# A change to a kernel

A Trainium2 kernel in raw Bass. Each change is traced through the code before it is run; then its result is given, and at the end why.

## The inputs

The reference program's inputs, by name, type and shape:

~~~text
x: float32 [8, 256, 128]
ctx_1024: float32 [8, 256, 128]
g_xattn: float32 [1]
g_ffn: float32 [1]
L0_xattn_Wq: float32 [128, 128]
L0_xattn_bq: float32 [128]
L0_xattn_Wk: float32 [128, 128]
L0_xattn_bk: float32 [128]
L0_xattn_Wv: float32 [128, 128]
L0_xattn_bv: float32 [128]
L0_xattn_Wo: float32 [128, 128]
L0_xattn_bo: float32 [128]
L0_ffn_wg: float32 [128, 8]
L0_ffn_W: float32 [8, 128, 128]
L0_ffn_b: float32 [8, 128]
~~~

## The kernel

This version passes the check below. Parts that the changes do not touch are left out, as marked.

~~~python
from contextlib import ExitStack
import concourse.bass as bass
from concourse import mybir
ALU = mybir.AluOpType
ACT = mybir.ActivationFunctionType
AX = mybir.AxisListType
F32 = mybir.dt.float32
BF16 = mybir.dt.bfloat16
P = 128
NB = 8
SEQ = 256
D = 128
# ... lines 13 to 16 left out
HALF = PAIRS // 2
EXPERTS = 8
CAPACITY = NB * SEQ // EXPERTS
SLOTS = 6
# ... lines 21 to 28 left out
DMA = 16
def build(nc, x, ctx_in, g_xattn, g_ffn, Wq, bq, Wk, bk, Wv, bv, Wo, bo, wg, W, b_exp, out):
    es = ExitStack()
    with es:
        def sb(name, shape, dt=F32):
            return es.enter_context(nc.sbuf_tensor(name, shape, dt))
# ... lines 35 to 38 left out
        q_scr = [nc.dram_tensor(f"q_scr{i}", (SLOTS, P, SEQ), BF16, kind="Internal").ap() for i in range(2)]
        k_scr = [nc.dram_tensor(f"k_scr{i}", (SLOTS, P, SEQ), BF16, kind="Internal").ap() for i in range(2)]
        ident = sb("ident", [P, P])
        identb = sb("identb", [P, P], BF16)
        before = sb("before", [P, P], BF16)
        ones = sb("ones", [P, P], BF16)
        rank = sb("rank", [P, TILES, EXPERTS])
        minus_half = sb("minus_half", [P, TILES])
# ... lines 47 to 63 left out
        xin = [sb(f"xin{i}", [P, TILES, D]) for i in range(2)]
        cin = [sb(f"cin{i}", [P, TILES, D]) for i in range(2)]
        xres = [sb(f"xres{i}", [P, TILES, D]) for i in range(2)]
        stat1 = sb("stat1", [P, TILES, 6])
        mv1 = sb("mv1", [P, TILES, 2])
        var1 = sb("var1", [P, TILES])
        rstd1 = sb("rstd1", [P, TILES])
# ... lines 71 to 73 left out
        parts = sb("parts", [P, 3, 2, SEQ], BF16)
        rest = sb("rest", [P, 2, SEQ])
        qz = [sb(f"qz{i}", [P, 2, 2, HALF, SEQ], BF16) for i in range(2)]
# ... lines 77 to 119 left out
        x_in, c_in = [sem("x_in0"), sem("x_in1")], [sem("c_in0"), sem("c_in1")]
        xr_in = sem("xr_in")
        split_out = sem("split_out")
        stack_in = [sem("stack_in0"), sem("stack_in1")]
        max_in = [sem("max_in0"), sem("max_in1")]
        stored = sem("stored")
        var1_ready, rstd1_ready, xn_ready = sem("var1_ready"), sem("rstd1_ready"), sem("xn_ready")
        frontT_mm, frontT_ready = sem("frontT_mm"), sem("frontT_ready")
        qk_mm, qk_ready = sem("qk_mm"), sem("qk_ready")
        part1_ready, rest_ready = sem("part1_ready"), sem("rest_ready")
        part2_ready, part3_ready = sem("part2_ready"), sem("part3_ready")
        v_mm, v_ready = sem("v_mm"), sem("v_ready")
        peak_mm, peak_read = sem("peak_mm"), sem("peak_read")
        hi_ready, mneg_ready = sem("hi_ready"), sem("mneg_ready")
        mT_mm, mT_ready = sem("mT_mm"), sem("mT_ready")
# ... lines 135 to 147 left out
        stat1_done, mv1_done = sem("stat1_done"), sem("mv1_done")
        stat2_done, mv2_done = sem("stat2_done"), sem("mv2_done")
        lmax_done, score_done, smax_done = sem("lmax_done"), sem("score_done"), sem("smax_done")
        lsum_done, lrec_done, counts_done = sem("lsum_done"), sem("lrec_done"), sem("counts_done")
        tail = sem("tail")
        wqk_in, wvo_in, we_in, small_in = sem("wqk_in"), sem("wvo_in"), sem("we_in"), sem("small_in")
        bias_in = sem("bias_in")
        ident_ready, const_ready, cleared, framed = sem("ident_ready"), sem("const_ready"), sem("cleared"), sem("framed")
        drawn = sem("drawn")
        wT_mm, wT_ready, weT_mm, weT_ready, tg_ready, gbo_ready = (
            sem("wT_mm"), sem("wT_ready"), sem("weT_mm"), sem("weT_ready"), sem("tg_ready"), sem("gbo_ready"))
        def wait(eng, s, batch, k=1, per=1, unit=1):
            if isinstance(batch, int):
                count = min(batch * per + k, NB * per)
                if count > 0:
                    eng.wait_ge(s, count * unit)
            else:
# ... lines 165 to 172 stand in the diff
            return ap[:, bass.ds(tile, TILES), :]
        def tile_of(eng, batch):
            return batch * TILES if isinstance(batch, int) else eng.snap(batch * TILES)
        def steps(eng, step):
            for n in range(-2, 2):
                step(n, n % 2, n // 2)
            with eng.Fori(1, NB // 2 - 1) as two:
                step(two * 2, 0, two)
                step(two * 2 + 1, 1, two)
            for n in range(NB - 2, NB + 2):
                step(n, n % 2, n // 2)
        block = es.enter_context(nc.Block())
        @block.sync
        def _(sp):
            x_rows = x.rearrange("b (t p) d -> p (b t) d", p=P)
            c_rows = ctx_in.rearrange("b (t p) d -> p (b t) d", p=P)
            def load_first():
                sp.dma_start(xin[0][:], rows(x_rows, 0)).then_inc(x_in[0], DMA)
                sp.dma_start(cin[0][:], rows(c_rows, 0)).then_inc(c_in[0], DMA)
                for col, vector in ((bq_col, bq), (bk_col, bk)):
                    sp.dma_start(col[:], vector.rearrange("(p r d) -> r d p", r=2, d=HD),
                                 allow_slow_non_contiguous=True).then_inc(bias_in, DMA)
                sp.dma_start(xin[1][:], rows(x_rows, TILES)).then_inc(x_in[1], DMA)
                sp.dma_start(cin[1][:], rows(c_rows, TILES)).then_inc(c_in[1], DMA)
                sp.dma_start(w_raw[:, 2], Wv).then_inc(wvo_in, DMA)
                sp.dma_start(w_raw[:, 3], Wo).then_inc(wvo_in, DMA)
                sp.dma_start(we_raw[:], W.rearrange("e f h -> f e h")).then_inc(we_in, DMA)
                sp.dma_start(gates[:, 0:1], g_xattn.unsqueeze(0).broadcast_to([P, 1])).then_inc(small_in, DMA)
                sp.dma_start(gates[:, 1:2], g_ffn.unsqueeze(0).broadcast_to([P, 1])).then_inc(small_in, DMA)
                sp.dma_start(bv_row[:], bv.unsqueeze(0).broadcast_to([P, D])).then_inc(small_in, DMA)
                sp.dma_start(bo_row[:], bo.unsqueeze(0).broadcast_to([P, D])).then_inc(small_in, DMA)
                sp.dma_start(wg_sb[:], wg).then_inc(small_in, DMA)
                sp.dma_start(be_sb[:], b_exp).then_inc(small_in, DMA)
            def load_stack(batch, par, half):
# ... lines 207 to 233 stand in the diff
                    wait(sp, x2_ready, n - 2)
# ... lines 235 to 254 stand in the diff
            o_rows = out.rearrange("b (t p) d -> p (b t) d", p=P)
            nc.gpsimd.memset(ident[:], 0.0).then_inc(drawn, 1)
            pool.wait_ge(drawn, 1)
            nc.gpsimd.affine_select(out=ident[:], in_=ident[:], compare_op=ALU.not_equal, fill=1.0, base=0,
                                    pattern=[[-1, P]], channel_multiplier=1).then_inc(ident_ready, 1)
            nc.gpsimd.memset(minus_half[:], -0.5).then_inc(ident_ready, 1)
            for i in range(2):
                nc.gpsimd.memset(kst[i][:], 1.0).then_inc(cleared, 1)
            nc.gpsimd.memset(ones[:], 1.0).then_inc(drawn, 1)
            pool.wait_ge(ident_ready, 2)
            nc.gpsimd.tensor_copy(identb[:], ident[:]).then_inc(const_ready, 1)
            pool.wait_ge(drawn, 2)
            nc.gpsimd.affine_select(out=before[:], in_=ones[:], compare_op=ALU.is_gt, fill=0.0, base=0,
# ... lines 268 to 273 stand in the diff
                nc.gpsimd.tensor_tensor(rest[:], qk[:], parts[:, 0], ALU.subtract).then_inc(rest_ready, 1)
                wait(pool, part2_ready, batch)
                wait(pool, split_out, batch - 1, 6, 6, DMA)
                nc.gpsimd.tensor_tensor(parts[:, 2], rest[:], parts[:, 1], ALU.subtract).then_inc(part3_ready, 1)
            def fold(batch, r):
                t, half = r // 2, r % 2
                wait(pool, scaled_ready, batch, r + 1, 4)
                nc.gpsimd.tensor_tensor(fold2[:], scaled[t][:, 4 * half:4 * half + 2],
                                        scaled[t][:, 4 * half + 2:4 * half + 4], ALU.add).then_inc(folded, 1)
                wait(pool, folded, batch, 2 * r + 1, 8)
                nc.gpsimd.tensor_tensor(fold1[:], fold2[:, 0], fold2[:, 1], ALU.add).then_inc(folded, 1)
                wait(pool, folded, batch, 2 * r + 2, 8)
                if half == 0:
                    wait(pool, base_ready, batch)
                    nc.gpsimd.tensor_tensor(first_sum[:, t], fold1[:], base[:, t], ALU.add).then_inc(first_half, 1)
                else:
                    wait(pool, first_half, batch, t + 1, TILES)
                    nc.gpsimd.tensor_tensor(rows(res[:], batch * TILES)[:, t], fold1[:], first_sum[:, t],
                                            ALU.add).then_inc(res_ready, 1)
# ... lines 293 to 301 stand in the diff
                        pool.wait_ge(gbo_ready, 1)
# ... lines 303 to 310 stand in the diff
                if live(n - 2):
                    for r in range(2 if isinstance(n, int) and n == NB + 1 else 4):
                        fold(n - 2, r)
                    wait(pool, res_ready, n - 2, 2, 2)
                    pool.dma_start(rows(o_rows, expert_tile), rows(res[:], expert_tile)).then_inc(stored, DMA)
            steps(pool, step)
            pool.wait_ge(stored, NB * DMA)
        @block.scalar
        def _(act):
            act.dma_start(w_raw[:, 0], Wq).then_inc(wqk_in, DMA)
            act.dma_start(w_raw[:, 1], Wk).then_inc(wqk_in, DMA)
            act.wait_ge(ident_ready, 1)
            nc.scalar.activation(warm[:], ident[:, 0:1], ACT.Exp)
            act.wait_ge(wT_mm, 2)
            nc.scalar.copy(wqT[:], front_ps[:, 0:D].rearrange("z (p r d) -> z r d p", r=2, d=HD)).then_inc(wT_ready, 1)
            nc.scalar.copy(wkT[:], front_ps[:, D:2 * D].rearrange("z (p r d) -> z r d p", r=2, d=HD)).then_inc(wT_ready, 1)
            act.wait_ge(bias_in, 2 * DMA)
# ... lines 328 to 336 left out
            def copy_max(batch, half):
                wait(act, mT_mm, batch, half + 1, 2)
                wait(act, max_in[half], batch - 1, 1, 1, DMA)
                nc.scalar.copy(mT[half][:], front_b[0:4 * HALF, 0:SEQ]).then_inc(mT_ready, 1)
            def copy_front(batch, par):
                wait(act, frontT_mm, batch)
                nc.scalar.copy(frontT[par][:], front_ps[:]).then_inc(frontT_ready, 1)
            def copy_qk(batch):
                wait(act, qk_mm, batch)
                wait(act, rest_ready, batch - 1)
                for t, bias in ((0, bq_col), (1, bk_col)):
                    last = nc.scalar.activation(qk[:, t], front_ps[:, t * SEQ:(t + 1) * SEQ], ACT.Identity,
                                                bias=bias[:, 0:1])
                last.then_inc(qk_ready, 1)
                first_part(batch)
            def first_part(batch):
                wait(act, qk_ready, batch)
                wait(act, split_out, batch - 1, 6, 6, DMA)
                nc.scalar.copy(parts[:, 0], qk[:]).then_inc(part1_ready, 1)
            def scale(batch, r):
                t, first = r // 2, 4 * (r % 2)
                wait(act, y_mm, batch, r + 1, 4)
                if isinstance(batch, int):
                    wait(act, folded, batch - 1, 2 * r + 1, 8)
                for i in range(4):
                    last = nc.scalar.activation(scaled[t][:, first + i], y_bank(batch, r)[:, i * D:(i + 1) * D], ACT.Copy,
                                                scale=share[:, t, first + i:first + i + 1])
# ... lines 364 to 369 stand in the diff
                for s in range(UNITS):
                    if live(n):
                        wait(act, st_mm, n, s + 1, UNITS)
                        wait(act, pv_mm, n - 1, s // 4 + 1, 4)
                        nc.scalar.activation(probs[:, s], st_ps[s % 2][:], ACT.Exp,
                                             scale=SCALE).then_inc(exp_ready, 1)
                    if s == 2 and live(n):
                        copy_max(n, 1)
                    if s == 1 and live(n - 1):
                        wait(act, pv_mm, n - 1, 4, 4)
                        wait(act, oT_mm, n - 2)
                        nc.scalar.copy(o_sb[:], o_ps[:]).then_inc(o_ready, 1)
# ... lines 382 to 394 stand in the diff
                            scale(n - 2, r)
                    if s == 9 and live(n + 1):
                        copy_max(n + 1, 0)
                    if s == 11 and live(n - 1):
                        wait(act, x2T_mm, n - 1)
                        nc.scalar.copy(x2T[nxt][:], post_ps[:, 0:SEQ]).then_inc(x2T_ready, 1)
                    if s == 15 and live(n - 1):
                        wait(act, lsub_ready, n - 1)
                        nc.scalar.activation(lexp[:], lsub[:], ACT.Exp).then_inc(lexp_ready, 1)
                if isinstance(n, int) and n == -2:
                    late_setup()
            steps(act, step)
        @block.vector
        def _(dve):
            def peak(batch, s):
                half, p, r = s // 8, (s % 8) // 2, s % 2
# ... lines 411 to 413 left out
            def split_max(batch, half):
                src = negmax[:, half].rearrange("z t r p -> z t (r p)")
                wait(dve, peak_read, batch, 8 * (half + 1), UNITS)
                nc.vector.tensor_copy(mneg[:, half, :, 0, :], src).then_inc(hi_ready, 1)
                wait(dve, hi_ready, batch, half + 1, 2)
                nc.vector.tensor_tensor(mneg[:, half, :, 1, :], src, mneg[:, half, :, 0, :],
                                        ALU.subtract).then_inc(mneg_ready, 1)
            def statistics(src, stat, stat_done):
                for t in range(TILES):
                    last = nc.vector.bn_stats(stat[:, t], src[:, t])
                last.then_inc(stat_done, 1)
            def variance(batch, stat, mv, var, mv_done, var_ready):
                for t in range(TILES):
                    last = nc.vector.bn_aggr(mv[:, t], stat[:, t])
                last.then_inc(mv_done, 1)
                wait(dve, mv_done, batch)
                nc.vector.tensor_scalar(var[:], mv[:, :, 1], EPS, None, ALU.add).then_inc(var_ready, 1)
            def norm(dst, src, mv, rstd, ready):
                for t in range(TILES):
                    last = nc.vector.tensor_scalar(dst[:, t], src[:, t], mv[:, t, 0:1], rstd[:, t:t + 1],
                                                   ALU.subtract, ALU.mult)
                last.then_inc(ready, 1)
            def front_norm(batch, par):
                wait(dve, rstd1_ready, batch)
                wait(dve, frontT_mm, batch - 1)
                norm(xn, xin[par], mv1, rstd1, xn_ready)
            def second_part(batch):
                wait(dve, rest_ready, batch)
                nc.vector.tensor_copy(parts[:, 1], rest[:]).then_inc(part2_ready, 1)
            def place_v(batch, par):
                wait(dve, v_mm, batch)
                wait(dve, pv_mm, batch - 2, 4, 4)
                if isinstance(batch, int) and batch == 0:
                    dve.wait_ge(small_in, 6 * DMA)
                for t in range(TILES):
                    dst = vaug[par][:, t].rearrange("z (p r) c -> z p (r c)", r=2)
                    for r in range(2):
                        last = nc.vector.tensor_tensor(
                            dst[:, :, r * (32 + HD):r * (32 + HD) + HD],
                            front_ps[:, t * D:(t + 1) * D].rearrange("z (p r d) -> z r p d", r=2, d=HD)[:, r],
                            bv_row[:].rearrange("z (p r d) -> z r p d", r=2, d=HD)[:, r], ALU.add)
                last.then_inc(v_ready, 1)
            def normalise(batch):
# ... lines 457 to 461 left out
                nc.vector.tensor_tensor(
                    attn[:].rearrange("z t (g r d) -> z (t g) r d", r=2, d=HD),
                    oT[:, :, 0:2 * HD].rearrange("z g (r d) -> z g r d", r=2),
                    rsum[:].unsqueeze(3).broadcast_to([P, TILES * PAIRS, 2, HD]), ALU.mult).then_inc(attn_ready, 1)
            def residual(batch, par):
                wait(dve, proj_mm, batch)
                wait(dve, xres_ready, batch)
                nc.vector.scalar_tensor_tensor(x2[par][:].rearrange("z t d -> z (t d)"), post_ps[:, 0:SEQ], tg[:, 0:1],
                                               xres[par][:].rearrange("z t d -> z (t d)"),
                                               ALU.mult, ALU.add).then_inc(x2_ready, 1)
                wait(dve, x2_ready, batch)
                statistics(x2[par], stat2, stat2_done)
            def choose(batch):
# ... lines 475 to 478 left out
                nc.vector.tensor_tensor(lsub[:], logits, lmax[:].unsqueeze(2).broadcast_to([P, TILES, EXPERTS]),
# ... lines 480 to 485 left out
                nc.vector.tensor_tensor(chosen[:], score[:], smax[:].unsqueeze(2).broadcast_to([P, TILES, EXPERTS]),
# ... lines 487 to 493 left out
                nc.vector.tensor_scalar(gate[:], lrec[:], tg[:, 1:2], None, ALU.mult).then_inc(gate_ready, 1)
            def keep(batch, par):
                wait(dve, loc_mm, batch)
                loc = post_ps[:, 0:TILES * EXPERTS].rearrange("z (t e) -> z t e", t=TILES)
                nc.vector.scalar_tensor_tensor(kept[:], loc, float(CAPACITY), chosen[:],
                                               ALU.is_lt, ALU.mult).then_inc(kept_ready, 1)
                nc.vector.tensor_tensor(counts[:], counts[:], chosen[:, 0], ALU.add).then_inc(counts_done, 1)
                wait(dve, kept_ready, batch)
                wait(dve, gate_ready, batch)
                nc.vector.tensor_tensor(share[:], kept[:], gate[:].unsqueeze(2).broadcast_to([P, TILES, EXPERTS]),
                                        ALU.mult).then_inc(share_ready, 1)
                wait(dve, counts_done, batch, 1, TILES)
                nc.vector.tensor_tensor(counts[:], counts[:], chosen[:, 1], ALU.add).then_inc(counts_done, 1)
            def take_base(batch, par):
                wait(dve, bias_mm, batch)
                if isinstance(batch, int):
# ... lines 510 to 518 stand in the diff
                for i in range(2):
                    frame = vaug[i][:].rearrange("z t (p r) c -> z t p (r c)", r=2)
# ... lines 521 to 533 stand in the diff
                    first = 4 * (r % 2)
                    wait(dve, y_mm, batch, r + 1, 4)
                    wait(dve, folded, batch - 1, 2 * r + 1, 8)
                    nc.vector.tensor_tensor(scaled[t][:, first:first + 4],
                                            y_bank(batch, r)[:].rearrange("z (e d) -> z e d", e=4),
                                            share[:, t, first:first + 4].unsqueeze(2).broadcast_to([P, 4, D]),
                                            ALU.mult).then_inc(tail, 1)
                steps_of = ((tail4, scaled[t][:, 0:4], scaled[t][:, 4:8]), (tail2, tail4[:, 0:2], tail4[:, 2:4]),
                            (tail1, tail2[:, 0:1], tail2[:, 1:2]))
                for i, (dst, a, b) in enumerate(steps_of):
                    dve.wait_ge(tail, 2 + i)
                    nc.vector.tensor_tensor(dst[:], a, b, ALU.add).then_inc(tail, 1)
                dve.wait_ge(tail, 5)
                wait(dve, base_ready, batch)
                nc.vector.tensor_tensor(rows(res[:], batch * TILES)[:, t], tail1[:, 0], base[:, t],
                                        ALU.add).then_inc(res_ready, 1)
            def gated_bias():
                dve.wait_ge(small_in, 6 * DMA)
                dve.wait_ge(tg_ready, 1)
                nc.vector.tensor_scalar(gbo_row[:], bo_row[:], tg[:, 0:1], None, ALU.mult).then_inc(gbo_ready, 1)
# ... lines 554 to 581 stand in the diff
                    if s == 5 and live(n - 2):
                        take_base(n - 2, cur)
                    if s == 7 and live(n + 1):
# ... lines 585 to 599 stand in the diff
                if isinstance(n, int) and n == NB + 1:
                    last_tile()
                if isinstance(n, int) and n == -2:
                    gated_bias()
            steps(dve, step)
        @block.tensor
        def _(pe):
            def turn_weights(pairs, ready):
                for dst, src in pairs:
                    last = nc.tensor.transpose(dst, src, ident[:])
                last.then_inc(ready, 1)
            pe.wait_ge(ident_ready, 1)
            pe.wait_ge(wqk_in, 2 * DMA)
            turn_weights([(front_ps[:, 0:D], w_raw[:, 0])], wT_mm)
            turn_weights([(front_ps[:, D:2 * D], w_raw[:, 1])], wT_mm)
            pe.wait_ge(wT_ready, 2)
            def late_setup():
# ... lines 617 to 622 left out
            def peak(batch, par, s):
                half, p, r = s // 8, s // 2, s % 2
                if s % 8 == 0:
                    wait(pe, stack_in[half], batch, 4, 4, DMA)
                wait(pe, peak_read, batch, s - 1, UNITS)
                for t in range(TILES):
                    last = nc.tensor.matmul(peak_ps[s % 2][:, t * SEQ:(t + 1) * SEQ],
                                            qz[par][0:QROWS, half, r, p % HALF, t * P:(t + 1) * P], kst[par][0:QROWS, p, :],
                                            start=True, stop=True)
                last.then_inc(peak_mm, 1)
            def scores(batch, par, s):
                half, t, g = s // 8, (s % 8) // 4, s % 4
                p = half * HALF + g
                if s % 8 == 0:
                    wait(pe, max_in[half], batch, 1, 1, DMA)
                wait(pe, exp_ready, batch, s - 1, UNITS)
                nc.tensor.matmul(st_ps[s % 2][:], kst[par][0:KROWS, p, t * P:(t + 1) * P], qz[par][0:KROWS, half, :, g, :],
                                 start=True, stop=True).then_inc(st_mm, 1)
            def values(batch, par, quarter):
                half, t = quarter // 2, quarter % 2
                wait(pe, exp_ready, batch, 4 * quarter + 4, UNITS)
                if quarter == 0:
                    wait(pe, v_ready, batch)
                    wait(pe, o_ready, batch - 1)
                for r in range(2):
                    for g in range(4):
                        last = nc.tensor.matmul(o_ps[32 * g:32 * g + 32, half * SEQ:(half + 1) * SEQ],
                                                vaug[par][:, t, 2 * (half * HALF + g) + r, :],
                                                probs[:, 4 * quarter + g, r, :],
# ... lines 652 to 657 stand in the diff
                    wait(pe, v_ready, batch)
                wait(pe, mneg_ready, batch, half + 1, 2)
                for t in range(TILES):
                    last = nc.tensor.transpose(front_b[0:4 * HALF, t * P:(t + 1) * P],
                                               mneg[:, half, t].rearrange("z a h -> z (a h)"), identb[:])
                last.then_inc(mT_mm, 1)
# ... lines 664 to 669 stand in the diff
                for i, src in ((0, xn), (1, cin[par])):
                    for t in range(TILES):
                        last = nc.tensor.transpose(front_ps[:, i * SEQ + t * P:i * SEQ + (t + 1) * P], src[:, t], ident[:])
                last.then_inc(frontT_mm, 1)
            def project_qk(batch, par):
                wait(pe, frontT_ready, batch)
                for i, w in ((0, wqT), (1, wkT)):
                    last = nc.tensor.matmul(front_ps[:, i * SEQ:(i + 1) * SEQ], w[:].rearrange("z r d p -> z (r d p)"),
                                            frontT[par][:, i], start=True, stop=True)
                last.then_inc(qk_mm, 1)
# ... lines 680 to 686 stand in the diff
                last.then_inc(v_mm, 1)
            def turn_o(batch):
                wait(pe, o_ready, batch)
                wait(pe, kept_ready, batch - 1)
                for t in range(TILES):
                    for half in range(2):
                        last = nc.tensor.transpose(post_ps[:, (t * 2 + half) * P:(t * 2 + half + 1) * P],
                                                   o_sb[:, half, t * P:(t + 1) * P], ident[:])
                last.then_inc(oT_mm, 1)
            def turn_attn(batch):
                wait(pe, attn_ready, batch)
                for t in range(TILES):
                    last = nc.tensor.transpose(post_ps[:, t * P:(t + 1) * P], attn[:, t], ident[:])
                last.then_inc(attnT_mm, 1)
            def project_o(batch):
                wait(pe, attnT_ready, batch)
                for t in range(TILES):
# ... lines 704 to 711 left out
            def route(batch, par):
                wait(pe, x2T_ready, batch)
                for t in range(TILES):
                    last = nc.tensor.matmul(post_ps[:, t * EXPERTS:(t + 1) * EXPERTS], x2T[par][:, t * P:(t + 1) * P],
                                            wg_sb[:], start=True, stop=True)
                last.then_inc(logit_mm, 1)
            def locate(batch):
                wait(pe, chosen_ready, batch)
                for t in range(TILES):
                    dst = post_ps[:, t * EXPERTS:(t + 1) * EXPERTS]
                    nc.tensor.matmul(dst, before[:], chosen[:, t], start=True, stop=False)
                    if t == 1:
                        nc.tensor.matmul(dst, ones[:], chosen[:, 0], start=False, stop=False)
                    last = nc.tensor.matmul(dst, ones[:], counts[:], start=False, stop=True)
# ... lines 726 to 735 left out
                                            start=True, stop=True)
                last.then_inc(bias_mm, 1)
            def expert(batch, par, r):
                t, first = r // 2, 4 * (r % 2)
                if isinstance(batch, int) and batch == NB - 1:
                    wait(pe, x2T_ready, batch)
                    wait(pe, scaled_ready, batch - 1, r + 1, 4)
                elif isinstance(batch, int) and batch == NB - 2:
                    wait(pe, peak_read, NB - 1, UNITS, UNITS)
                    wait(pe, exp_ready, NB - 1, UNITS, UNITS)
                elif r == 0:
                    wait(pe, base_ready, batch)
                else:
                    wait(pe, scaled_ready, batch, r, 4)
                nc.tensor.matmul(y_bank(batch, r)[:], x2T[par][:, t * P:(t + 1) * P],
                                 weT[:, first:first + 4].rearrange("z e d -> z (e d)"), start=True, stop=True).then_inc(y_mm, 1)
            def step(n, cur, two):
# ... lines 753 to 761 stand in the diff
                    if live(n):
                        scores(n, cur, s)
                    if s == 0 and live(n - 2):
                        locate(n - 2)
                    if s == 2 and live(n):
                        turn_max(n, 1)
                    if s == 1 and live(n - 1):
                        values(n - 1, nxt, 3)
                    if s in VALUES_AT and live(n):
                        values(n, cur, VALUES_AT.index(s))
                    if s == 3 and live(n - 2):
# ... lines 773 to 786 stand in the diff
                        expert(n - 2, cur, EXPERT_AT.index(s))
                    if s == 9 and live(n + 1):
                        if isinstance(n, int) and n == -1:
                            pe.wait_ge(const_ready, 10)
                            pe.wait_ge(small_in, 6 * DMA)
# ... lines 792 to 798 stand in the diff
                if isinstance(n, int) and n == NB:
                    for r in range(4):
                        expert(n - 1, nxt, r)
                if isinstance(n, int) and n == -2:
                    late_setup()
            steps(pe, step)
_INS = ['x', 'ctx_1024', 'g_xattn', 'g_ffn', 'L0_xattn_Wq', 'L0_xattn_bq', 'L0_xattn_Wk', 'L0_xattn_bk',
        'L0_xattn_Wv', 'L0_xattn_bv', 'L0_xattn_Wo', 'L0_xattn_bo', 'L0_ffn_wg', 'L0_ffn_W', 'L0_ffn_b']
def kernel(**inputs):
    import numpy as _np
    import concourse.bacc as _bacc
    from concourse.bass_utils import run_bass_kernel_spmd as _run
    nc = _bacc.Bacc("TRN2", target_bir_lowering=False, num_devices=1)
    arrays, args = {}, []
    for name in _INS:
        a = _np.ascontiguousarray(inputs[name])
        arrays[f"in_{name}"] = a
        args.append(nc.dram_tensor(f"in_{name}", a.shape, mybir.dt.from_np(a.dtype), kind="ExternalInput").ap())
# ... lines 817 to 820 left out
~~~

## The check

Each version is built for the chip and then run in the instruction-level simulator with its race detector on. The run must end, and the outputs must be finite and agree with the reference within bounds. A version can fail by a data race, a semaphore race, a deadlock, NaN or inf, wrong values, a read of memory that it has not written, or a refusal by the build. The simulator fills memory that was never written with NaN and refuses most reads of bytes that still belong to an earlier tile.

## Change 1, to the kernel above

~~~diff
--- before.py
+++ after.py
@@ -165,8 +165,12 @@
                 eng.wait_ge(s, batch * (per * unit) + k * unit)
         def live(batch):
             return not isinstance(batch, int) or 0 <= batch < NB
-        def front_in_step(n):
-            return live(n + 2) and not (isinstance(n, int) and n == -1)
+        def front_of(n, cur, two):
+            if isinstance(n, int) and n == -1:
+                return 2, 0, 1
+            if isinstance(n, int) and (n == 0 or not live(n + 2)):
+                return None, None, None
+            return n + 2, cur, two + 1
         def y_bank(batch, r):
             return (peak_ps + st_ps)[r] if isinstance(batch, int) and batch >= NB - 2 else y_ps
         def rows(ap, tile):
@@ -207,27 +211,39 @@
                 wait(sp, st_mm, batch - 2, UNITS // 2 * (half + 1), UNITS)
                 wait(sp, split_out, batch, 6, 6, DMA)
                 if isinstance(batch, int) and batch < 2:
-                    sp.wait_ge(cleared, 4)
+                    sp.wait_ge(cleared, 3 + batch)
                 pairs = slice(half * HALF, (half + 1) * HALF)
                 for r in range(2):
                     for dst, scr in ((kst[par][r * HROWS:(r + 1) * HROWS, pairs, :], k_scr[par]),
                                      (qz[par][r * HROWS:(r + 1) * HROWS, half, r, :, :], q_scr[par])):
                         src = scr.rearrange("s (r d p) q -> r s d p q", r=2, d=HD)[r, :, :, pairs, :]
                         sp.dma_start(dst, src.rearrange("s d p q -> s d (p q)")).then_inc(stack_in[half], DMA)
+            def store_parts(batch, par):
+                for part, ready, q_slots, k_slots in (
+                        (0, part1_ready, slice(0, 3), slice(1, 6, 2)),
+                        (1, part2_ready, slice(3, 5), slice(2, 5, 2)),
+                        (2, part3_ready, slice(5, 6), slice(0, 1))):
+                    wait(sp, ready, batch)
+                    for t, scr, slots in ((0, q_scr[par], q_slots), (1, k_scr[par], k_slots)):
+                        dst = scr[slots].rearrange("s z q -> z s q")
+                        src = parts[:, part, t, :].unsqueeze(1).broadcast_to(list(dst.shape))
+                        sp.dma_start(dst, src).then_inc(split_out, DMA)
             def load_max(batch, par, half):
                 wait(sp, mT_ready, batch, half + 1, 2)
                 sp.dma_start(qz[par][QROWS:KROWS, half].rearrange("a r p q -> a (r p) q"),
                              mT[half][:]).then_inc(max_in[half], DMA)
             def step(n, cur, two):
                 nxt = 1 - cur
-                front_tile, attend_tile = tile_of(sp, n + 2), tile_of(sp, n)
+                front, par, pair = front_of(n, cur, two)
+                front_tile = None if front is None else tile_of(sp, front)
+                attend_tile = tile_of(sp, n)
                 if isinstance(n, int) and n == -2:
                     load_first()
-                elif live(n + 2) and not (isinstance(n, int) and n == -1):
-                    wait(sp, xn_ready, n)
-                    sp.dma_start(xin[cur][:], rows(x_rows, front_tile)).then_inc(x_in[cur], DMA)
-                    wait(sp, frontT_mm, n)
-                    sp.dma_start(cin[cur][:], rows(c_rows, front_tile)).then_inc(c_in[cur], DMA)
+                elif front is not None:
+                    wait(sp, xn_ready, front - 2)
+                    sp.dma_start(xin[par][:], rows(x_rows, front_tile)).then_inc(x_in[par], DMA)
+                    wait(sp, frontT_mm, front - 2)
+                    sp.dma_start(cin[par][:], rows(c_rows, front_tile)).then_inc(c_in[par], DMA)
                 if live(n + 1):
                     load_stack(n + 1, nxt, 1)
                 if live(n):
@@ -235,20 +251,19 @@
                     wait(sp, xres_ready, n - 1)
                     sp.dma_start(xres[cur][:], rows(x_rows, attend_tile)).then_inc(xr_in, DMA)
                     load_max(n, cur, 1)
-                if live(n + 2):
-                    for part, ready, q_slots, k_slots in (
-                            (0, part1_ready, slice(0, 3), slice(1, 6, 2)),
-                            (1, part2_ready, slice(3, 5), slice(2, 5, 2)),
-                            (2, part3_ready, slice(5, 6), slice(0, 1))):
-                        wait(sp, ready, n + 2)
-                        for t, scr, slots in ((0, q_scr[cur], q_slots), (1, k_scr[cur], k_slots)):
-                            dst = scr[slots].rearrange("s z q -> z s q")
-                            src = parts[:, part, t, :].unsqueeze(1).broadcast_to(list(dst.shape))
-                            sp.dma_start(dst, src).then_inc(split_out, DMA)
-                if live(n + 1):
-                    load_max(n + 1, nxt, 0)
-                if live(n + 2):
-                    load_stack(n + 2, cur, 0)
+                if isinstance(n, int) and n == -1:
+                    store_parts(1, 1)
+                    load_stack(1, 1, 0)
+                    load_max(0, 0, 0)
+                    sp.wait_ge(stack_in[1], 4 * DMA)
+                    store_parts(2, 0)
+                else:
+                    if front is not None:
+                        store_parts(front, par)
+                    if live(n + 1):
+                        load_max(n + 1, nxt, 0)
+                    if live(n + 2):
+                        load_stack(n + 2, cur, 0)
             steps(sp, step)
         @block.gpsimd
         def _(pool):
@@ -268,6 +283,9 @@
                                     pattern=[[1, P]], channel_multiplier=-1).then_inc(const_ready, 1)
             for e in range(EXPERTS):
                 nc.gpsimd.memset(rank[:, :, e:e + 1], float(EXPERTS - e)).then_inc(const_ready, 1)
+            def front_root(batch):
+                wait(pool, var1_ready, batch)
+                nc.gpsimd.tensor_tensor(rstd1[:], var1[:], minus_half[:], ALU.pow).then_inc(rstd1_ready, 1)
             def split(batch):
                 wait(pool, part1_ready, batch)
                 wait(pool, part2_ready, batch - 1)
@@ -293,9 +311,11 @@
             def step(n, cur, two):
                 nxt = 1 - cur
                 expert_tile = tile_of(pool, n - 2)
-                if live(n + 2):
-                    wait(pool, var1_ready, n + 2)
-                    nc.gpsimd.tensor_tensor(rstd1[:], var1[:], minus_half[:], ALU.pow).then_inc(rstd1_ready, 1)
+                front, par, pair = front_of(n, cur, two)
+                if isinstance(n, int) and n == -1:
+                    split(1)
+                elif front is not None:
+                    front_root(front)
                 if live(n - 1):
                     wait(pool, xr_in, n - 1, 1, 1, DMA)
                     if isinstance(n, int):
@@ -303,8 +323,10 @@
                     nc.gpsimd.tensor_tensor(xres[nxt][:], xres[nxt][:],
                                             gbo_row[:].unsqueeze(1).broadcast_to([P, TILES, D]),
                                             ALU.add).then_inc(xres_ready, 1)
-                if live(n + 2):
-                    split(n + 2)
+                if isinstance(n, int) and n < 0:
+                    front_root(n + 3)
+                if front is not None:
+                    split(front)
                 if live(n - 1):
                     wait(pool, var2_ready, n - 1)
                     nc.gpsimd.tensor_tensor(rstd2[:], var2[:], minus_half[:], ALU.pow).then_inc(rstd2_ready, 1)
@@ -364,6 +386,7 @@
                 last.then_inc(scaled_ready, 1)
             def step(n, cur, two):
                 nxt = 1 - cur
+                front, par, pair = front_of(n, cur, two)
                 if isinstance(n, int) and n == -1:
                     copy_front(1, 1)
                     copy_qk(1)
@@ -382,13 +405,13 @@
                     if s == 3 and live(n - 2):
                         wait(act, shareT_mm, n - 2)
                         nc.scalar.copy(shareT[:], y_ps[0:EXPERTS, 0:SEQ]).then_inc(shareT_ready, 1)
-                    if s == 4 and front_in_step(n):
-                        copy_front(n + 2, cur)
+                    if s == 4 and front is not None:
+                        copy_front(front, par)
                     if s == 6 and live(n - 1):
                         wait(act, attnT_mm, n - 1)
                         nc.scalar.copy(attnT[:], post_ps[:, 0:SEQ]).then_inc(attnT_ready, 1)
-                    if s == 6 and front_in_step(n):
-                        copy_qk(n + 2)
+                    if s == 6 and front is not None:
+                        copy_qk(front)
                     if s in EXPERT_AT and live(n - 2):
                         r = EXPERT_AT.index(s)
                         if not (isinstance(n, int) and n == NB + 1 and r >= 2):
@@ -510,9 +533,10 @@
                     wait(dve, res_ready, batch - 1, 2, 2)
                 nc.vector.tensor_tensor(base[:].rearrange("z t d -> z (t d)"), y_ps[:, 0:SEQ],
                                         x2[par][:].rearrange("z t d -> z (t d)"), ALU.add).then_inc(base_ready, 1)
+            def clear_stack(i):
+                nc.vector.memset(qz[i][:].rearrange("z h r p q -> z (h r p q)").bitcast(mybir.dt.uint32), 0).then_inc(cleared, 1)
             def clear():
                 for i in range(2):
-                    nc.vector.memset(qz[i][:].rearrange("z h r p q -> z (h r p q)").bitcast(mybir.dt.uint32), 0).then_inc(cleared, 1)
                     nc.vector.memset(vaug[i][:], 0.0).then_inc(framed, 1)
                 nc.vector.memset(counts[:], 0.0)
                 dve.wait_ge(framed, 2)
@@ -521,13 +545,13 @@
                     for r in range(2):
                         column = r * 32 + 2 * HD + r
                         nc.vector.memset(frame[:, :, :, column:column + 1], 1.0)
+                clear_stack(1)
             def first_norm():
                 dve.wait_ge(x_in[1], DMA)
                 statistics(xin[1], stat1, stat1_done)
                 wait(dve, stat1_done, 1)
                 variance(1, stat1, mv1, var1, mv1_done, var1_ready)
                 front_norm(1, 1)
-                second_part(1)
             def last_tile():
                 batch, t = NB - 1, 1
                 for r in (2, 3):
@@ -554,28 +578,33 @@
             def step(n, cur, two):
                 nxt = 1 - cur
                 if isinstance(n, int) and n == -1:
-                    first_norm()
+                    second_part(1)
+                    place_v(0, 0)
+                front, par, pair = front_of(n, cur, two)
+                if isinstance(n, int) and n == -2:
+                    clear_stack(0)
                 if live(n):
                     split_max(n, 1)
                 for s in range(UNITS):
                     if s == 9 and live(n - 1):
                         wait(dve, stat2_done, n - 1)
-                    if s == 1 and front_in_step(n):
-                        wait(dve, stat1_done, n + 2)
+                    if s == 1 and front is not None:
+                        wait(dve, stat1_done, front)
                     if live(n + 1):
                         peak(n + 1, s)
                     if s == 0 and live(n - 2):
                         weigh(n - 2)
-                    if s == 0 and front_in_step(n):
-                        wait(dve, x_in[cur], two + 1, 1, 1, DMA)
-                        statistics(xin[cur], stat1, stat1_done)
+                    if s == 0 and front is not None:
+                        wait(dve, x_in[par], pair, 1, 1, DMA)
+                        statistics(xin[par], stat1, stat1_done)
                     if s == 1 and live(n - 2):
                         keep(n - 2, cur)
-                    if s == 1 and front_in_step(n):
-                        variance(n + 2, stat1, mv1, var1, mv1_done, var1_ready)
-                    if s == 2 and front_in_step(n):
-                        front_norm(n + 2, cur)
+                    if s == 1 and front is not None:
+                        variance(front, stat1, mv1, var1, mv1_done, var1_ready)
+                    if s == 2 and front is not None:
+                        front_norm(front, par)
                         if isinstance(n, int) and n == -2:
+                            first_norm()
                             clear()
                     if s == 3 and live(n - 1):
                         normalise(n - 1)
@@ -585,15 +614,15 @@
                         split_max(n + 1, 0)
                     if s == 8 and live(n - 1):
                         residual(n - 1, nxt)
-                    if s == 8 and front_in_step(n):
-                        second_part(n + 2)
+                    if s == 8 and front is not None:
+                        second_part(front)
                     if s == 9 and live(n - 1):
                         variance(n - 1, stat2, mv2, var2, mv2_done, var2_ready)
                     if s == 10 and live(n - 1):
                         wait(dve, rstd2_ready, n - 1)
                         wait(dve, x2T_mm, n - 2)
                         norm(x2n, x2[nxt], mv2, rstd2, x2n_ready)
-                    if s == 12 and live(n + 1):
+                    if s == 12 and live(n + 1) and not (isinstance(n, int) and n == -1):
                         place_v(n + 1, nxt)
                     if s == 13 and live(n - 1):
                         choose(n - 1)
@@ -652,6 +681,9 @@
                                                 start=(t == 0 and r == 0), stop=(t == 1 and r == 1))
                 last.then_inc(pv_mm, 1)
             def turn_max(batch, half):
+                if isinstance(batch, int) and batch < 2:
+                    wait(pe, qk_ready, 2)
+                    wait(pe, mT_ready, 0, 1 + batch - (half == 0 and batch == 0), 2)
                 if half == 0:
                     wait(pe, qk_ready, batch + 1)
                 else:
@@ -664,6 +696,8 @@
             def turn_front(batch, par, two):
                 if isinstance(batch, int) and batch == 1:
                     wait(pe, qk_ready, 0)
+                if isinstance(batch, int) and batch == 2:
+                    wait(pe, v_ready, 0)
                 wait(pe, mT_ready, batch - 2, 2, 2)
                 wait(pe, xn_ready, batch)
                 wait(pe, c_in[par], two, 1, 1, DMA)
@@ -680,7 +714,9 @@
             def project_v(batch, par):
                 if isinstance(batch, int) and batch == 0:
                     pe.wait_ge(wT_ready, 4)
-                wait(pe, mT_ready, batch, 1, 2)
+                    wait(pe, qk_ready, 1)
+                else:
+                    wait(pe, mT_ready, batch, 1, 2)
                 for t in range(TILES):
                     last = nc.tensor.matmul(front_ps[:, t * D:(t + 1) * D], frontT[par][:, 1, t * P:(t + 1) * P], wvT[:],
                                             start=True, stop=True)
@@ -753,9 +789,11 @@
                 nxt = 1 - cur
                 if isinstance(n, int) and n == 0:
                     pe.wait_ge(weT_ready, 2)
+                front, par, pair = front_of(n, cur, two)
                 if isinstance(n, int) and n == -1:
                     turn_front(1, 1, 0)
                     project_qk(1, 1)
+                    project_v(0, 0)
                 for s in range(UNITS):
                     if live(n + 1):
                         peak(n + 1, nxt, s)
@@ -773,14 +811,14 @@
                         turn_share(n - 2)
                     if s == 3 and live(n - 1):
                         turn_o(n - 1)
-                    if s == 4 and front_in_step(n):
-                        turn_front(n + 2, cur, two + 1)
+                    if s == 4 and front is not None:
+                        turn_front(front, par, pair)
                     if s == 5 and live(n - 2):
                         expert_bias(n - 2)
                     if s == 6 and live(n - 1):
                         turn_attn(n - 1)
-                    if s == 6 and front_in_step(n):
-                        project_qk(n + 2, cur)
+                    if s == 6 and front is not None:
+                        project_qk(front, par)
                     if s == 8 and live(n - 1):
                         project_o(n - 1)
                     if s in EXPERT_AT and live(n - 2) and not (isinstance(n, int) and n == NB + 1):
@@ -792,7 +830,7 @@
                         turn_max(n + 1, 0)
                     if s == 11 and live(n - 1):
                         turn_x2(n - 1)
-                    if s == 12 and live(n + 1):
+                    if s == 12 and live(n + 1) and not (isinstance(n, int) and n == -1):
                         project_v(n + 1, nxt)
                     if s == 13 and live(n - 1):
                         route(n - 1, nxt)
~~~

### Trace

1. Hunks in diff order.
- `front_of` replaces `front_in_step`: n=-1 gives batch 2, parity 0, pair 1; n=0, or an n whose n+2 is not live, gives none; otherwise n+2.
- sync: the `cleared` threshold becomes `3 + batch`; `store_parts` becomes a function (`parts`, `q_scr`, `k_scr`, `split_out`); the n=-1 step gets its own order of stores, `load_stack` and `load_max`; the `xin`/`cin` loads use `front`.
- gpsimd: `front_root` (`var1`, `rstd1`); `split(1)` opens n=-1, and `front_root(n + 3)` is added for n<0.
- scalar: `copy_front` and `copy_qk` use `front`.
- vector: `clear_stack` (`qz`, `cleared`); `first_norm` moves to n=-2, s=2; `second_part(1)` and `place_v(0, 0)` move to the head of n=-1.
- tensor: new waits in `turn_max`, `turn_front` and `project_v`; `project_v(0, 0)` moves to the head of n=-1; `turn_front`/`project_qk` use `front`.

2. Indices from `front_of`.
- n=-2: two=-1, so batch 0, parity 0, pair 0.
- n=-1: batch 2, parity 0, pair 1.
- n=0: none.
- n=1: two=0, so batch 3, parity 1, pair 1.
- Loop trip two=1: n=2 gives batch 4, pair 2.
- n=5 gives batch 7; n=6 gives none.
- `x_in[0]` for batch 2 needs 2*16=32, matching its second load. Each batch from 0 to 7 is fronted once, with batch 1 done by the special lines.

3. Can `cleared >= 3` pass without `kst[0]` and `qz[0]`?
- Pool contributes two increments, with `kst[0]` first. Vector contributes `clear_stack(0)`, then `clear_stack(1)`.
- `clear_stack(1)` follows `front_norm(0)`, which waits for `rstd1_ready`. Pool raises that after both `kst` memsets in its queue.
- The first three increments are therefore always the two `kst` clears and `qz[0]`. Batch 1 waits for 4. The line `wait(dve, rstd1_ready, batch)` settles this.

4. Front of batches 0 and 1 in n=-2.
- Vector writes `var1` for 0, Pool runs `front_root(0)`, and Vector norms batch 0. It then runs `first_norm`: statistics, `var1` for 1, and `front_norm(1, 1)`, which waits for `frontT_mm` 1.
- Tensor reaches `turn_front(0, 0, 0)` at s=4, needing only `xn_ready` 1 and `c_in[0]` 16, so `frontT_mm` comes.
- Pool runs `front_root(1)` on `var1_ready` 2, before `split(0)`. Vector raises that before `second_part(0)`, so there is no cycle here.
- `rstd1` is rewritten only after `var1_ready` 2, which stands behind norm(0) on Vector's FIFO queue.

5. Head of n=-1.
- Tensor: `turn_front(1, 1, 0)` waits for `qk_ready` 1 and `xn_ready` 2. Its `mT_ready` count is (-1)*2+2=0, so that wait is skipped. `project_qk(1, 1)` follows.
- `project_v(0, 0)` waits for `qk_ready` 2, so `front_ps` has been read by Scalar before it is overwritten.
- Vector: `second_part(1)`, then `place_v(0, 0)` on `v_mm` 1, with `small_in` at 96. `vaug[0]` was cleared earlier on Vector's own queue.
- Pool: `split(1)` uses `part1_ready` 2, `part2_ready` 1 and `split_out` 96.
- All of these can proceed.

6. SP's order at n=-1. `load_stack(1, 1, 0)` now precedes `load_max(0, 0, 0)`; before, it followed.
- Tensor's `peak(0, 0, 0)` waits for `stack_in[0]` at 64. `load_stack(1, 1, 0)` adds four more completions to that semaphore.
- The old `load_max` waited for `mT_ready` 1, which needs `turn_max(0, 0)` at s=9, so the 64 had already been seen.
- In the new order SP passes `part1_ready`..`part3_ready` of batch 1, `split_out` 192 and `cleared` 4. None of them needs Tensor's peak wait, and none is a wait on `stack_in[0]`.
- The Trainium skill (DMA: Bandwidth & Descriptors) says that when two in-flight DMAs share a semaphore, engine completions of the later one can fill the earlier one's count. SP's later `stack_in[1]` wait concerns another semaphore and comes afterwards.
- The question stays open as a possible semaphore race on `stack_in[0]`.

7. Tensor at n=-1, s=4. The call is `turn_front(2, 0, 1)`. Its waits in order are `wait(pe, v_ready, 0)`, giving 1, then `wait(pe, mT_ready, batch - 2, 2, 2)`.
- `wait` computes min(0*2+2, 16)=2, so Tensor waits for `mT_ready >= 2`.
- The printed incrementer is `copy_max` on Scalar. `copy_max(n + 1, 0)` at n=-1 stands at s=9 and gives the first increment. `copy_max(n, 1)` needs `live(n)`, so the second comes at n=0, s=2.
- Is any increment there earlier? At n=-2, `live(n + 1)` is false, so none comes from that step. Extra hidden increments would upset the two-per-batch count that the passing code's waits use.
- Previously batch 2's turn ran at n=0, s=4, after `turn_max(0, 1)` at s=2 of the same step, so the count could be reached.

8. Can Scalar or anything else break the wait?
- `copy_max(0, 0)` needs `mT_mm` 1 from `turn_max(0, 0)`, which Tensor issues at n=-1, s=9, behind the blocked s=4 instruction on the same stream.
- `turn_max(0, 0)` itself also has the new `wait(pe, qk_ready, 2)`, count 3, which needs `copy_qk(2)`, hence `project_qk(2, 0)`, hence `turn_front(2, 0, 1)`.
- Scalar stands at its own s=4 in `copy_front(2, 0)`, waiting for `frontT_mm` 3.
- The cycle is closed twice: by Tensor's program order and by `qk_ready`. It depends on no timing. Tensor never leaves s=4.

9. Remaining places.
- `turn_max` for batch 0, half 0 has an `mT_ready` count of 0; half 1 needs 1; batch 1 needs 2. These could be met if the step were reached.
- `store_parts(2, 0)` overwrites `q_scr[0]` after `wait_ge(stack_in[1], 4 * DMA)` and after `load_max(0, 0, 0)`. SP blocks in that `load_max` on `mT_ready` 1, so it never gets there.
- `clear_stack` writes uint32 zeros over whole-word bf16 rows in SBUF, as the old line did. No new allocation appears.

10. Weighing. The circular wait at `mT_ready >= 2` is certain on every schedule. The unordered `stack_in[0]` increments of step 6 can occur slightly before the stall, so a semaphore race report is the main rival; whether it is raised depends on how the detector treats DMAs of one queue. The forecast is a hang in the prologue: Tensor stuck in `turn_front(2, 0, 1)`, with Scalar and SP waiting behind it.

Verdict before the run: it deadlocks (chance of passing: 3 in 100).

### Result

The version failed with a semaphore race.

~~~text
SemaphoreRace: SP (I-103) increments semaphore 106:stack_in0 from 64 to 80 and is not ordered after PE (I-2276)'s wait for it >= 64, which can be met by SP (I-78) (incremented it to 16), SP (I-79) (incremented it to 32), SP (I-80) (incremented it to 48), SP (I-81) (incremented it to 64) and also by SP (I-79) (incremented it to 32), SP (I-80) (incremented it to 48), SP (I-81) (incremented it to 64) and this update: on hardware the wait may pass after either.
~~~

## Why change 1 failed

Another version passed the same check. Against the failing version:

~~~diff
--- before.py
+++ after.py
@@ -253,8 +253,8 @@
                     load_max(n, cur, 1)
                 if isinstance(n, int) and n == -1:
                     store_parts(1, 1)
+                    load_max(0, 0, 0)
                     load_stack(1, 1, 0)
-                    load_max(0, 0, 0)
                     sp.wait_ge(stack_in[1], 4 * DMA)
                     store_parts(2, 0)
                 else:
@@ -698,7 +698,8 @@
                     wait(pe, qk_ready, 0)
                 if isinstance(batch, int) and batch == 2:
                     wait(pe, v_ready, 0)
-                wait(pe, mT_ready, batch - 2, 2, 2)
+                else:
+                    wait(pe, mT_ready, batch - 2, 2, 2)
                 wait(pe, xn_ready, batch)
                 wait(pe, c_in[par], two, 1, 1, DMA)
                 for i, src in ((0, xn), (1, cin[par])):
~~~

The four loads of `load_stack(0, 0, 0)` (I-78 to I-81) bring `stack_in[0]` to 64. `peak(0, 0, 0)` waits for that through `wait(pe, stack_in[half], batch, 4, 4, DMA)`. At n=-1, SP runs `load_stack(1, 1, 0)` before `load_max(0, 0, 0)`. Its waits are `split_out` 192 and `cleared` 4, since the `st_mm` count is negative; neither depends on that PE wait, and neither is a wait on `stack_in[0]`, which I-78 to I-81 raise. I-103 may therefore supply the fourth 16 in place of I-78, which is the alternative the message names.

The rule comes from the message: an increment that could help meet an earlier wait must be ordered after it, or after the increments that the wait counted. Before the change, `load_max(n + 1, nxt, 0)` stood ahead of `load_stack(n + 2, cur, 0)`. It waits for `mT_ready` 1, raised by `copy_max(0, 0)` after `turn_max(0, 0)`, which PE issues at s=9, behind the `peak(0, 0, 0)` wait.

The repair's swap restores that chain, a cure. Its `else` is needed as well: without it PE blocks at s=4 on `mT_ready >= 2` and never reaches `turn_max(0, 0)`.

No run shows harm on a chip by the race: the Trainium skill (DMA: Bandwidth & Descriptors) reports stale reads when in-flight DMAs share a semaphore, and here SP waits for `split_out` 192, raised by later stores of its own queue, before it issues I-103. By the code, PE's wait for `mT_ready` 2 would hang a chip (not run).

The trace in hindsight. Step 6 found the exact fault but left it open: "The question stays open as a possible semaphore race on `stack_in[0]`." Step 10 then ranked it below the hang because the race was only something that "can occur". That misjudged an ordering check: the missing order is a property of the program.

The printed code settled which comes first. SP's path to `load_stack(1, 1, 0)` needs `split_out` 192, so `part3_ready` of batch 1, so `project_qk(1, 1)`, which PE issues before the peaks. Nothing on it needs PE past s=4. SP thus issues I-103 although PE stalls, and a hang is declared only once nothing can move.

Steps 7 and 8 recount correctly: the wait is for 2, and the second `mT_ready` increment comes from `copy_max(n, 1)` at n=0. The passing version drops that wait for batch 2 with `else`, so it lacks this hang too. No run shows the hang by itself.

To carry over. When a change moves a DMA ahead of a wait, look for an earlier wait on the same completion semaphore that only the removed order held before the new increments. If the queue can still reach that DMA while another engine is stuck, and without waiting for the increments that the earlier wait counts, rank the race ahead of the hang.
